# Mamba block and top-two expert layer, pipelined over eight batches

A Trainium2 kernel in raw Bass, and a series of changes to it. Each change is traced through the code, then its result is given.

The kernel overlaps three stages: the state scan of batch `w.b`, the prologue (`PRO`) of batch `w.p` and the epilogue with the expert layer (`EPI`) of batch `w.e`. A period with a scan has 64 steps. In each step ACT makes two `dA` tiles, Pool two `dbu` tiles, DVE scans both and adds two state parts that PE has transposed, and the remaining time goes to pieces. At build time `plan` gives each piece a row from `needs` and `ROOM`, and `parts` shifts it by `LAG` for each engine but PE. PE pieces take three PSUM banks in rotation, and weights pass through two `wslot` buffers in the fixed order of `blocks`. All ordering between engines is by hand-written semaphore counts such as `bank_full`, `bank_taken`, `xd_ready` and `delta_ready`.

## The inputs

The reference program's inputs, by name, type and shape:

~~~text
L0_attn_hidden_states: float32 [8, 512, 512]
L0_attn_in_proj_w: float32 [2048, 512]
L0_attn_conv_w: float32 [1024, 4]
L0_attn_conv_b: float32 [1024]
L0_attn_x_proj_w: float32 [64, 1024]
L0_attn_dt_proj_w: float32 [1024, 32]
L0_attn_dt_proj_b: float32 [1024]
L0_attn_A_log: float32 [1024, 16]
L0_attn_D: float32 [1024]
L0_attn_out_proj_w: float32 [512, 1024]
L0_ffn_gate_w: float32 [8, 512]
L0_ffn_expert_w: float32 [8, 512, 512]
L0_ffn_expert_b: float32 [8, 512]
~~~

## The kernel

This version passes the check below. Parts that the changes do not touch are left out, as marked.

~~~python
from contextlib import ExitStack
import concourse.bass as bass
from concourse import mybir
ALU = mybir.AluOpType
ACT = mybir.ActivationFunctionType
F32 = mybir.dt.float32
U32 = mybir.dt.uint32
I32 = mybir.dt.int32
AX = mybir.AxisListType
P = 128
NB = 8
L = 512
DM = 512
DI = 2 * DM
NS = 16
RANK = DM // 16
TAPS = 4
NE = 8
TOP = 2
KD = DM // P
ND = DI // P
NT = L // P
KX = RANK + 2 * NS
HALF = DI // DM
EPS = 1e-5
TILES = (TOP * L + NE * (P - 1)) // P
FORI = 3
USES_BANK = ("z", "yT", "out", "x1T", "gate", "count", "rank", "wT", "bias", "xsT", "moe", "x", "xproj", "Ct", "yinit", "dt")
QUARTERS = ND // 2
STEPS = NS * QUARTERS
NH = HALF * NT
BANKS = 3
Z_SLOTS = 4
def each(name, n):
    return [(name, j) for j in range(n)]
def by_half(name):
    return [(name, h, t) for h in range(HALF) for t in range(NT)]
EPI = [("load_res",)] + by_half("out") + by_half("yT") + by_half("z") + [("ln1",), ("ln1x",)] + each("x1T", NT) \
    + [("gate",), ("count",), ("rank",), ("place",)] + each("scatter", NT) + [("load_E",), ("route",), ("wT",)] + each("xsT", TILES) \
    + each("bias", NT) + each("moe", TILES) + each("gather", NT) + each("combine", NT) + [("ln2",), ("ln2x",), ("store",)]
PRO = [("load_hx",)] + each("x", ND) + each("sig", ND) + [("load_hz",)] + each("xproj", 2) + [("Ct",)] + each("skip", ND) + each("yinit", ND) + each("dt", ND)
def needs(x):
    name, k = x[0], x[-1]
    i = x[1] * NT + x[2] if len(x) == 3 else None
    def half(name, i):
        return (name, i // NT, i % NT)
    if name == "z":
        return [(half("yT", i - Z_SLOTS), 0), (half("z", i - 1), 2 if i == NT else 0)]
    if name == "yT":
        return [(half("z", i), 3), (half("out", i - 4), 0)]
    if name == "out":
        return [(half("yT", i), 2), (half("out", i - 1), 2 if i == NT else 0)]
    return {
        "ln1": [(half("out", HALF * NT - 1), 1)], "ln1x": [(("ln1",), 2)], "x1T": [(("ln1x",), 1)], "gate": [(("x1T", NT - 1), 2)],
        "count": [(("gate",), 2)], "rank": [(("count",), 0)], "place": [(("rank",), 1)], "scatter": [(("place",), 2 + (k == NT - 1))],
        "load_E": [(("place",), 1)], "route": [(("place",), 1)], "wT": [(("route",), 1)],
        "bias": [(("wT",), 2), (("scatter", NT - 1), 3), (("bias", k - 1), 3)] if name == "bias" else [],
        "xsT": [(("scatter", NT - 1), 3), (("xsT", k - 2), 2), (("moe", k - 4), 0)] if name == "xsT" else [],
        "moe": [(("xsT", k), 2), (("moe", k - 2), 2)] if name == "moe" else [],
        "gather": [(("moe", TILES - 1), 4)], "combine": [(("gather", NT - 1), 3)], "ln2": [(("combine", NT - 1), 0)],
        "ln2x": [(("ln2",), 2)], "store": [(("ln2x",), 0)],
        "load_hx": [(half("z", HALF * NT - 1), 0)], "load_hz_e": [(half("z", HALF * NT - 1), 0)],
        "x": [(("load_hx",), 2), (("x", k - 1), 1), (("x", k - 2), 3)] if name == "x" else [],
        "sig": [(("x", k), 4)], "load_hz": [(("x", ND - 1), 0)], "xproj": [(("sig", ND - 1), 3)], "Ct": [(("xproj", 1), 2)],
        "yinit": [(("skip", k), 1)] if name == "yinit" else [],
        "skip": [(("sig", ND - 2 + k), 3) if k < 2 else (("yinit", k - 2), 1)] if name == "skip" else [],
        "dt": [(("xproj", 1), 2), (("yinit", ND - 1), 1), (("dt", k - 1), 1), (("dt", k - 2), 3)] if name == "dt" else [],
    }.get(name, [])
SHARES = {"z": 4, "x": 4, "out": 4, "moe": 4, "xproj": 4}
COST = {"yT": 0.5, "x1T": 0.5, "xsT": 0.5, "yinit": 0.5, "gate": 0.4, "count": 0.1, "rank": 0.2, "Ct": 0.1}
ROOM = 4.2
LAG = {
    "act": {"sig": 0, "skip": 0, "gate": 2},
    "dve": {"x": 2, "z": 2, "ln1": 0, "ln1x": 0, "place": 0, "route": 0, "combine": 0, "ln2": 0, "ln2x": 0},
    "pool": {"sig": 2, "scatter": 0, "gather": 0, "dt": 4},
}
DEFAULT_LAG = {"sp": 0, "act": 1, "dve": 1, "pool": 1}
def plan(pieces):
    shares, through, waiting, over, at = [], {}, list(pieces), 0.0, 0
    while waiting:
        room, row = ROOM + min(over, 0.0), []
        ready = True
        while ready and room > 0:
            ready = [x for x in waiting if all(p not in pieces or (p in through and through[p] + d <= at) for p, d in needs(x))][:1]
            for x in ready:
                started = sum(1 for r in shares + [row] for y, _ in r if y == x)
                for share in range(started, SHARES.get(x[0], 1)):
                    if room <= 0:
                        break
                    if x[0] in USES_BANK:
                        row.append((x, share))
                        room -= COST.get(x[0], 1.0)
                else:
                    waiting.remove(x)
                    through[x] = at
                    continue
                waiting.remove(x)
                waiting.insert(0, x)
        over = room
        shares.append(row)
        at += 1
    return shares, through
class Segment:
    def __init__(self, pieces, blocks, next_blocks, steps=STEPS):
        self.shares, self.through = plan(pieces)
        self.steps = steps
        self.use = {x: k for k, x in enumerate(x for row in self.shares for x, share in row if share == 0)}
        self.blocks = blocks
        self.place = {x: (s, k) for s in range(2) for k, x in enumerate(blocks[s])}
        self.after = {x: (blocks[s] + next_blocks[s:s + 1])[k + 1:k + 2] for x, (s, k) in self.place.items()}
    def parts(self, engine):
        rows = [[] for _ in range(self.steps or 1)]
        if engine == "pe":
            parts = [(at, x) for at, row in enumerate(self.shares) for x in row]
        else:
            parts = sorted(((at + LAG.get(engine, {}).get(x[0], DEFAULT_LAG[engine]), x) for x, at in self.through.items()), key=lambda p: p[0])
        for at, x in parts:
            rows[min(len(rows) - 1, at)].append(x)
        return rows
def slots(*parts):
    return [sum([p[s] for p in parts], []) for s in range(2)]
W_ZO = [[("Wz", 0), ("Wz", 1)], [("Wo", 0), ("Wo", 1)]]
W_X = [[("Wx", 0)], [("Wx", 1)]]
W_E = [[("We", k) for k in range(1, TILES, 2)], [("We", k) for k in range(0, TILES, 2)]]
FIRST_X, FIRST_ZO = [("Wx", 0), ("Wx", 1)], [("Wz", 0), ("Wo", 0)]
FULL = EPI[:EPI.index(("xsT", 0))] + PRO + EPI[EPI.index(("xsT", 0)):]
SEG_FIRST = Segment([x for x in PRO if x != ("load_hz",)], W_X, FIRST_X, 0)
SEG_PRO = Segment(PRO, W_X, FIRST_ZO)
SEG_FULL = Segment(FULL, slots(W_ZO, W_X, W_E), FIRST_ZO)
SEG_EPI = Segment(EPI + [("load_hz_e",)], slots(W_ZO, W_E), FIRST_ZO)
SEG_LAST = Segment(EPI, slots(W_ZO, W_E), [], 0)
PRO_USES, EPI_USES = len(SEG_PRO.use) // BANKS, len(SEG_EPI.use) // BANKS
PRO_W, EPI_W = [len(x) for x in SEG_PRO.blocks], [len(x) for x in SEG_EPI.blocks]
assert len(SEG_PRO.use) == BANKS * PRO_USES and len(SEG_EPI.use) == BANKS * EPI_USES
def block_of(piece):
    name = piece[0]
    if name == "z":
        return ("Wz", piece[1]), piece[2] == NT - 1
    if name == "out":
        return ("Wo", piece[1]), piece[2] == NT - 1
    if name == "moe":
        return ("We", piece[1]), True
    if name == "x":
        return ("Wx", piece[1] // KD), piece[1] % KD == KD - 1
    return None, False
LAST_READER = {block_of(x)[0]: x for x in PRO + EPI if block_of(x)[1]}
class When:
    def __init__(self, seg, b, odd, bank_base, w_base):
        self.seg, self.b, self.odd = seg, b, odd
        self.e, self.p = b - 1, b + 1
        self.bank_base, self.w_base = bank_base, w_base
    def bank(self, piece):
        k = self.seg.use[piece]
        return k % BANKS, self.bank_base + k // BANKS + 1
    def weights(self, block):
        s, k = self.seg.place[block]
        return s, self.w_base[s] + (k + 1)
def periods(engine, period, last):
    def w_base(pros, epis):
        return [pros * PRO_W[s] + epis * EPI_W[s] for s in range(2)]
# ... lines 161 to 170 left out
def build(nc, hid, hidT, w_inT, conv_w, conv_b, w_xT, w_dtT, dt_b, A_log, D, w_outT, gateT, w_expT, exp_b, ident_c, before_c, ramp_c, out):
    with ExitStack() as ctx:
        def sb(name, shape, dt=F32):
            return ctx.enter_context(nc.sbuf_tensor(name, shape, dt))
        def sem(name):
            return ctx.enter_context(nc.semaphore(name))
        def pair(name):
            return [sem(f"{name}{s}") for s in range(2)]
# ... lines 179 to 223 left out
        wt = sb("wt", [P, NT, NE])
        over = sb("over", [P, NE, NT])
        tiles = sb("tiles", [P, NE])
        end = sb("end", [P, NE])
        begin = sb("begin", [P, NE])
        row = sb("row", [P, NT, NE])
        hit_row = sb("hit_row", [P, NT, TOP, NE])
        place = sb("place", [P, NT, TOP], U32)
        past = sb("past", [1, TILES, NE])
        owner = sb("owner", [1, TILES])
        tile_expert = sb("tile_expert", [1, TILES], I32)
        ysb = [sb("ysb", [P, DM])[:, :], xpre[1][:, TAPS - 1:]]
        zy = [xpre[0][:, TAPS - 1:], xpre[1][:, TAPS - 1:], zs[0][:, :], zs[1][:, :]]
        dA = [ctx.enter_context(nc.psum_tensor(f"dA{s}", [P, L], F32)) for s in range(2)]
        hTp = [ctx.enter_context(nc.psum_tensor(f"hTp{s}", [P, DM], F32)) for s in range(3)]
        bank = [ctx.enter_context(nc.psum_tensor(f"bank{s}", [P, 512], F32)) for s in range(BANKS)]
        b_dram = nc.dram_tensor("b_scratch", (NB, NS, L), F32).ap()
        xs_dram = nc.dram_tensor("sorted_tokens", (TILES * P, DM), F32).ap()
        ys_dram = nc.dram_tensor("sorted_results", (TILES * P, DM), F32).ap()
        const_in = sem("const_in")
        negA_ready = sem("negA_ready")
        pads_ready = sem("pads_ready")
        w_loaded = pair("w_loaded")
        hidT_in = sem("hidT_in")
        res_in = sem("res_in")
# ... lines 249 to 289 left out
        seen, seen_sp, seen_pool = sem("seen"), sem("seen_sp"), sem("seen_pool")
        def tok(t):
            return slice(t * P, (t + 1) * P)
        def block_src(block):
            kind, h = block
            cols = slice(h * DM, (h + 1) * DM)
            if kind == "Wx":
                src = w_inT[:, cols]
            elif kind == "Wz":
                src = w_inT[:, DI + h * DM:DI + (h + 1) * DM]
            elif kind == "Wo":
                src = w_outT[cols, :]
            else:
                src = w_expT[h]
            return src.rearrange("(k p) n -> p k n", p=P)
        NCONST = 12
        def tile_slot(k):
            return k % 2, k // 2 + 1, (TILES + 1 - k % 2) // 2
        def choices(t):
            return tokT[:, t, :], (zs[0][:, :], zs[1][:, :], ysb[0], xpre[0][:, TAPS - 1:])[t]
        blk = ctx.enter_context(nc.Block())
        @blk.sync
        def _(sync):
# ... lines 313 to 323 left out
            sync.wait_ge(pads_ready, 5)
            sync.dma_start(xs_dram.rearrange("(k p) c -> p k c", p=P), ysb[0].unsqueeze(1).broadcast_to((P, TILES, DM))).then_inc(xs_zeroed, 16)
            def load_B(b, n):
                sync.dma_start(Bbc[n % 2][:, :], b_dram[b, n:n + 1, :].broadcast_to((P, L))).then_inc(b_loaded[n % 2], 16)
            def load_expert(w, k):
                sync.sem_inc(seen_sp, 1)
                e = sync.value_load(tile_expert[0:1, k:k + 1], min_val=0, max_val=NE - 1)
                s = w.weights(("We", k))[0]
                sync.dma_start(wslot[s][:, :, :], block_src(("We", e))).then_inc(w_loaded[s], 16)
            def load_tokens(k):
                s = k % 2
                sync.dma_start(zs[s][:, :], xs_dram[k * P:(k + 1) * P, :]).then_inc(xs_in[s], 16)
            def piece(w, x):
# ... lines 337 to 356 left out
                elif name == "store":
                    for t in range(NT):
                        sync.wait_ge(out_ready, w.e * NT + (t + 1))
                        sync.dma_start(out[w.e, tok(t), :], res[:, t, :]).then_inc(out_stored, 16)
                elif name == "load_E":
                    sync.wait_ge(owner_ready, w.e + 1)
# ... lines 363 to 395 left out
            def period(w):
                for step, pieces in enumerate(w.seg.parts("sp")):
                    n, q = step // QUARTERS, step % QUARTERS
                    if w.seg.steps and q == 0:
                        if not (w.seg is SEG_PRO and n == 0):
                            sync.wait_ge(dbu_done, w.b * (NS * ND) + n * ND)
                        if n + 1 < NS:
                            load_B(w.b, n + 1)
                        elif w.seg is not SEG_EPI:
                            load_B(w.p, 0)
                    for x in pieces:
                        piece(w, x)
                if w.seg is SEG_FIRST:
                    sync.wait_ge(b_stored, 16)
                    load_B(w.p, 0)
# ... lines 411 to 413 left out
        def _(pe):
            def accumulate(dst, lhs, rhs, n, share=None):
                for k in range(n) if share is None else range(n * share // 4, n * (share + 1) // 4):
                    mm = nc.tensor.matmul(dst, lhs(k), rhs(k), start=(k == 0), stop=(k == n - 1))
                return mm
            def state_part(G, n, i, first):
                g, t = i // NT, i % NT
                if t == 0:
                    pe.wait_ge(scan_done, G * ND + (g + 1) * KD)
                if not (first and n == 0 and i < 3):
                    pe.wait_ge(acc_done, G * NH + (i - 2 if i >= 3 else (-1, 0, -2)[i]))
                for j in range(KD):
                    mm = nc.tensor.transpose(hTp[i % 3][:, tok(j)], hst[n % 2][:, g * KD + j, tok(t)], ident[:, :])
                mm.then_inc(hT_done, 1)
            def piece(w, x, share):
                name = x[0]
# ... lines 430 to 434 left out
                if block:
                    slot_w, loads = w.weights(block)
                    W = wslot[slot_w]
                    if share == 0:
                        pe.wait_ge(w_loaded[slot_w], loads * 16)
                if name == "x":
                    j = x[1]
                    if j == 0 and share == 0:
                        pe.wait_ge(hidT_in, 16 if w.seg is SEG_FIRST else w.p * 32)
                    mm = accumulate(ps[:, :], lambda k: W[:, k, tok(j % KD)], lambda k: hT[:, k, :], KD, share)
                elif name == "xproj":
                    c = slice(x[1] * (L // 2), (x[1] + 1) * (L // 2))
                    if share == 0:
                        pe.wait_ge(x_ready, w.p * ND + ND)
                    mm = accumulate(ps[0:KX, c], lambda k: w_x[:, k, :], lambda k: u[1 - w.odd][:, k, c], ND, share)
                elif name == "Ct":
                    sx, vx = w.bank(("xproj", 1))
                    pe.wait_ge(bank_taken[sx], vx)
                    for t in range(NT):
                        mm = nc.tensor.matmul(ps[:, t * NS:(t + 1) * NS], xdbl[0:KX, tok(t)], ident[0:KX, RANK + NS:KX], start=True, stop=True)
                elif name == "yinit":
                    j = x[1]
                    pe.wait_ge(xd_ready, w.p * ND + (j + 1))
                    for t in range(NT):
                        mm = nc.tensor.transpose(ps[:, tok(t)], side[j % 2][:, tok(t)], ident[:, :])
                elif name == "dt":
                    j = x[1]
                    mm = nc.tensor.matmul(ps[:, :], w_dt[:, j * P:(j + 1) * P], xdbl[0:RANK, :], start=True, stop=True)
                elif name == "z":
                    t = x[2]
                    if x[1] == 0 and t == 0 and share == 0:
                        pe.wait_ge(hidT_in, 2 * NB * 16 if w.seg is SEG_LAST else w.e * 32 + 48)
                    mm = accumulate(ps[:, :], lambda k: hT[:, k, tok(t)], lambda k: W[:, k, :], KD, share)
                elif name == "yT":
                    h, t = x[1], x[2]
                    pe.wait_ge(yg_done, w.e * (HALF * NT) + (h * NT + t + 1))
                    for k in range(KD):
                        mm = nc.tensor.transpose(ps[:, tok(k)], zy[t][:, tok(k)], ident[:, :])
                elif name == "out":
                    h, t = x[1], x[2]
                    sy, vy = w.bank(("yT", h, t))
                    if share == 0:
                        pe.wait_ge(bank_taken[sy], vy)
                    mm = accumulate(ps[:, :], lambda k: tokT[:, k, tok(t)], lambda k: W[:, k, :], KD, share)
                elif name == "x1T":
# ... lines 480 to 483 left out
                elif name == "gate":
                    for t in (NT - 2, NT - 1):
                        sy, vy = w.bank(("x1T", t))
                        pe.wait_ge(bank_taken[sy], vy)
                    for t in range(NT):
                        mm = accumulate(ps[:, t * NE:(t + 1) * NE], lambda k: tokT[:, k, tok(t)], lambda k: gate[:, k, :], KD)
# ... lines 490 to 493 left out
                elif name == "bias":
                    t = x[1]
                    sy, vy = w.bank(("wT",))
                    pe.wait_ge(bank_taken[sy], vy)
                    mm = nc.tensor.matmul(ps[:, :], wTs[:, tok(t)], expb, start=True, stop=True)
                elif name == "count":
# ... lines 500 to 519 left out
                if share == SHARES.get(name, 1) - 1:
                    mm.then_inc(bank_full[s], 1)
            def period(w):
                first = w.seg is SEG_PRO
                for step, pieces in enumerate(w.seg.parts("pe")):
                    n, q = step // QUARTERS, step % QUARTERS
                    m = n if q == 3 else n - 1
                    parts = (2 * ((q + 1) % QUARTERS), 2 * ((q + 1) % QUARTERS) + 1)
                    if not w.seg.steps or (first and m < 0):
                        parts = ()
                    for i in parts[:1]:
                        state_part(w.b * NS + m, m % NS, i, first)
                    for x, share in pieces:
                        piece(w, x, share)
                    for i in parts[1:]:
                        state_part(w.b * NS + m, m % NS, i, first)
            def last(w):
                for i in range(2, NH):
                    state_part(NB * NS - 1, NS - 1, i, False)
                period(w)
# ... lines 540 to 543 left out
        def _(act):
            nc.scalar.preload_act_table_set("natural_log_exp_and_others")
            act.wait_ge(const_in, 16 * NCONST)
            nc.scalar.activation(negA[:, :, :], negA[:, :, :], ACT.Exp).then_inc(negA_ready, 1)
            act.wait_ge(negA_ready, 2)
            act.wait_ge(pads_ready, 3)
            def rsqrt(w, base):
                act.wait_ge(mv_ready, w.e * (2 * NT) + (base + 1) * NT)
                nc.scalar.activation(lnv[:, :], mv[:, :, 1], ACT.Ln, bias=eps[:, 0:1]).then_inc(lnv_ready, 1)
                act.wait_ge(lnv_ready, w.e * 2 + (base + 1))
                nc.scalar.activation(rstd[:, :], lnv[:, :], ACT.Exp, scale=-0.5).then_inc(rstd_ready, 1)
            def piece(w, x):
                name = x[0]
# ... lines 557 to 560 left out
                if name == "x":
# ... lines 562 to 564 left out
                    nc.scalar.activation(u[1 - w.odd][:, j, :], ps[:, :], ACT.Identity, bias=cb[:, j:j + 1], scale=cw[:, j, TAPS - 1:TAPS])
                    nc.scalar.activation(xpre[j % 2][:, TAPS - 1:], ps[:, :], ACT.Copy).then_inc(bank_taken[s], 1)
                elif name == "sig":
                    j, base = x[1], w.p * (3 * ND) + 3 * x[1]
# ... lines 569 to 571 left out
                    act.wait_ge(conv_done, w.p * ND + (j + 1))
                    nc.scalar.activation(a, u[1 - w.odd][:, j, :], ACT.Exp, scale=-1.0).then_inc(sig_step, 1)
                    act.wait_ge(sig_step, base + 1)
                    nc.scalar.activation(a, a, ACT.Ln, bias=1.0).then_inc(sig_step, 1)
                    act.wait_ge(sig_step, base + 2)
                    nc.scalar.activation(a, a, ACT.Exp, scale=-1.0).then_inc(sig_step, 1)
                elif name == "xproj":
                    c = slice(x[1] * (L // 2), (x[1] + 1) * (L // 2))
                    if not (isinstance(w.p, int) and w.p == 0):
                        act.wait_ge(b_stored, w.p * 16)
                    nc.scalar.activation(xdbl[:, c], ps[0:KX, c], ACT.Copy).then_inc(bank_taken[s], 1)
                elif name == "yinit":
                    j = x[1]
                    if w.seg is SEG_FULL:
                        act.wait_ge(yg_done, w.e * (HALF * NT) + HALF * NT)
                    nc.scalar.activation(y[1 - w.odd][:, :, j * P:(j + 1) * P], ps[:, :].rearrange("p (t d) -> p t d", t=NT),
                                         ACT.Copy).then_inc(bank_taken[s], 1)
                elif name == "skip":
                    j = x[1]
                    act.wait_ge(x_ready, w.p * ND + ND)
                    if j > 1:
                        sy, vy = w.bank(("yinit", j - 2))
                        act.wait_ge(bank_full[sy], vy)
                    nc.scalar.activation(side[j % 2][:, :], u[1 - w.odd][:, j, :], ACT.Copy, scale=dskip[:, j:j + 1]).then_inc(xd_ready, 1)
                elif name == "dt":
                    j, a = x[1], side[x[1] % 2]
                    if not (isinstance(w.p, int) and w.p == 0 and j < 2):
                        act.wait_ge(delta_ready, w.p * ND + (j - 1))
                    nc.scalar.activation(a[:, :], ps[:, :], ACT.Abs, bias=dtb[:, j:j + 1]).then_inc(sp_step, 1)
                    nc.scalar.activation(delta[1 - w.odd][:, j, :], ps[:, :], ACT.Relu, bias=dtb[:, j:j + 1]).then_inc(bank_taken[s], 1)
                    act.wait_ge(sp_step, w.p * (2 * ND) + (2 * j + 1))
                    nc.scalar.activation(a[:, :], a[:, :], ACT.Exp, scale=-1.0).then_inc(sp_step, 1)
                    act.wait_ge(sp_step, w.p * (2 * ND) + (2 * j + 2))
                    nc.scalar.activation(a[:, :], a[:, :], ACT.Ln, bias=1.0).then_inc(sp_ready, 1)
                elif name == "z":
                    i = x[1] * NT + x[2]
                    if i == 0:
                        act.wait_ge(combined, w.e * (TOP * NT) + 1)
                    if i > 1:
                        act.wait_ge(yg_done, w.e * (HALF * NT) + (i - 1))
                    base = w.e * (2 * HALF * NT) + 2 * i
                    a = side[i % 2][:, :]
                    nc.scalar.activation(zy[i % Z_SLOTS], ps[:, :], ACT.Copy)
                    nc.scalar.activation(a, ps[:, :], ACT.Exp, scale=-1.0).then_inc(bank_taken[s], 1)
                    act.wait_ge(bank_taken[s], v)
                    nc.scalar.activation(a, a, ACT.Ln, bias=1.0).then_inc(zsig_step, 1)
                    act.wait_ge(zsig_step, base + 1)
                    nc.scalar.activation(a, a, ACT.Exp, scale=-1.0).then_inc(zsig_step, 1)
                elif name in ("yT", "x1T", "xsT"):
                    t = x[-1] % NT
                    nc.scalar.activation(tokT[:, :, tok(t)], ps[:, :].rearrange("p (k t) -> p k t", k=KD), ACT.Copy).then_inc(bank_taken[s], 1)
                elif name == "ln1":
                    rsqrt(w, 0)
                elif name == "ln2":
                    rsqrt(w, 1)
                elif name == "gate":
                    act.wait_ge(gap_ready, w.e + 1)
                    nc.scalar.activation(eg[:, :], gap[:, :], ACT.Exp).then_inc(eg_ready, 1)
                elif name == "moe":
                    slot, come, tiles_in = tile_slot(x[1])
                    if come > 1:
                        act.wait_ge(ys_stored[slot], w.e * (16 * tiles_in) + 16 * (come - 1))
                    nc.scalar.activation(ysb[slot], ps[:, :], ACT.Copy).then_inc(bank_taken[s], 1)
                elif name == "wT":
                    nc.scalar.activation(wTs, ps[0:NE, :], ACT.Copy).then_inc(bank_taken[s], 1)
            def period(w):
                for step, pieces in enumerate(w.seg.parts("act")):
                    n, q = step // QUARTERS, step % QUARTERS
                    if w.seg.steps:
                        for j in (2 * q, 2 * q + 1):
                            if n == 0:
                                act.wait_ge(u_ready, w.b * ND + (j + 1))
                            if not (w.seg is SEG_PRO and n == 0 and j < 2):
                                act.wait_ge(scan_done, w.b * (NS * ND) + (n * ND + j - 1))
                            nc.scalar.activation(dA[j % 2][:, :], delta[w.odd][:, j, :], ACT.Exp, scale=negA[:, j, n:n + 1]).then_inc(exp_done, 1)
                    for x in pieces:
                        piece(w, x)
            periods(act, period, period)
        @blk.gpsimd
        def _(pool):
            def piece(w, x):
                if x[0] == "scatter":
# ... lines 654 to 657 left out
                    for c in range(TOP):
                        nc.gpsimd.indirect_dma_start(xs_dram[:, :], bass.IndirectOffsetOnAxis(ap=place[:, t, c:c + 1], axis=0),
                                                     res[:, t, :], None).then_inc(scattered, 16)
                elif x[0] == "gather":
                    t = x[1]
# ... lines 663 to 667 left out
                    for c in range(TOP):
                        nc.gpsimd.indirect_dma_start(choices(t)[c], None, ys_dram[:, :],
                                                     bass.IndirectOffsetOnAxis(ap=place[:, t, c:c + 1], axis=0)).then_inc(gathered, 16)
                elif x[0] == "sig":
                    j, x_j = x[1], u[1 - w.odd][:, x[1], :]
                    pool.wait_ge(sig_step, w.p * (3 * ND) + 3 * (j + 1))
                    nc.gpsimd.tensor_tensor(x_j, x_j, side[j % 2][:, :], ALU.mult).then_inc(x_ready, 1)
                elif x[0] == "dt":
                    delta_of(w, x[1])
            def delta_of(w, j):
                d, x_j = delta[1 - w.odd][:, j, :], u[1 - w.odd][:, j, :]
                pool.wait_ge(sp_ready, w.p * ND + (j + 1))
                nc.gpsimd.tensor_tensor(d, d, side[j % 2][:, :], ALU.add).then_inc(delta_ready, 1)
                pool.wait_ge(delta_ready, w.p * ND + (j + 1))
                nc.gpsimd.tensor_tensor(x_j, d, x_j, ALU.mult).then_inc(u_ready, 1)
            def period(w):
                for step, pieces in enumerate(w.seg.parts("pool")):
                    n, q = step // QUARTERS, step % QUARTERS
                    if w.seg.steps:
                        if q == 0:
                            pool.wait_ge(b_loaded[n % 2], w.b * (16 * NS // 2) + 16 * (n // 2 + 1))
                        for j in (2 * q, 2 * q + 1):
                            if n == 0:
                                pool.wait_ge(u_ready, w.b * ND + (j + 1))
                            if not (w.seg is SEG_PRO and n == 0 and j < 4):
                                pool.wait_ge(scan_done, w.b * (NS * ND) + (n * ND + j - 3))
                            nc.gpsimd.tensor_tensor(dbu[j % 4][:, :], u[w.odd][:, j, :], Bbc[n % 2][:, :], ALU.mult).then_inc(dbu_done, 1)
                    for x in pieces:
                        piece(w, x)
# ... lines 697 to 699 left out
        def _(dve):
            for s in range(2):
                nc.vector.memset(xpre[s][:, 0:TAPS - 1], 0.0).then_inc(pads_ready, 1)
            dve.sem_inc(combined, 1)
            nc.vector.memset(eps[:, :], EPS).then_inc(pads_ready, 1)
            nc.vector.memset(ysb[0], 0.0).then_inc(pads_ready, 1)
            nc.vector.memset(ones[:, :], 1.0).then_inc(pads_ready, 1)
            dve.wait_ge(negA_ready, 1)
            nc.vector.tensor_scalar(negA[:, :, :], negA[:, :, :], -1.0, None, ALU.mult).then_inc(negA_ready, 1)
            def state_part(G, n, i, odd, first):
                g, t = i // NT, i % NT
                y_part = y[odd][:, t, g * DM:(g + 1) * DM]
                dve.wait_ge(hT_done, G * NH + (i + 1))
                if not (first and n == 0):
                    dve.wait_ge(acc_done, G * NH + (i + 1 - NH))
                nc.vector.scalar_tensor_tensor(y_part, hTp[i % 3][:, :], Ct[odd][:, t, n:n + 1], y_part, ALU.mult, ALU.add).then_inc(acc_done, 1)
            ROUTE_STEPS = 2 * NT + 12
            def norm(w, base, t):
                dve.wait_ge(rstd_ready, w.e * 2 + (base + 1))
                return nc.vector.tensor_scalar(res[:, t, :], res[:, t, :], mv[:, t, 0:1], rstd[:, t:t + 1], ALU.subtract, ALU.mult)
            def stats(w, base, t):
                nc.vector.bn_stats(st[:, t, :], res[:, t, :]).then_inc(st_done, 1)
            def aggregate(w, base):
                for t in range(NT):
                    dve.wait_ge(st_done, w.e * (2 * NT) + (base * NT + t + 1))
                    dve.sem_inc(seen, 1)
                    nc.vector.bn_aggr(mv[:, t, :], st[:, t, :]).then_inc(mv_ready, 1)
            def piece(w, x):
# ... lines 728 to 732 left out
                if name == "x":
# ... lines 734 to 736 left out
                    for k in range(TAPS - 1):
# ... lines 738 to 740 left out
                        tap = nc.vector.scalar_tensor_tensor(x_j, xpre[j % 2][:, k:k + L], cw[:, j, k:k + 1], x_j, ALU.mult, ALU.add)
                        tap.then_inc(conv_done if k == TAPS - 2 else tap_done, 1)
                elif name == "Ct":
                    nc.vector.tensor_copy(Ct[1 - w.odd][:, :, :], ps[:, 0:NT * NS].rearrange("p (t n) -> p t n", t=NT)).then_inc(bank_taken[s], 1)
                elif name == "z":
                    h, t = x[1], x[2]
# ... lines 747 to 749 left out
                    dve.wait_ge(acc_done, w.e * (NS * NH) + ((NS - 1) * NH + h * NT + t + 1))
                    nc.vector.tensor_tensor(zy[t], zy[t], y[1 - w.odd][:, t, h * DM:(h + 1) * DM], ALU.mult).then_inc(zy_done, 1)
                    dve.wait_ge(zy_done, i + 1)
                    dve.wait_ge(zsig_step, i * 2 + 2)
                    nc.vector.tensor_tensor(zy[t], zy[t], side[t % 2][:, :], ALU.mult).then_inc(yg_done, 1)
                elif name == "out":
                    h, t = x[1], x[2]
                    if h == 0 and t == 0:
                        dve.wait_ge(res_in, w.e * 16 + 16)
                    if h:
                        so, vo = w.bank(("out", 0, t))
                        dve.wait_ge(bank_taken[so], vo)
                    nc.vector.tensor_tensor(res[:, t, :], ps[:, :], res[:, t, :], ALU.add).then_inc(bank_taken[s], 1)
                    if h:
                        dve.wait_ge(bank_taken[s], v)
# ... lines 765 to 770 left out
                elif name == "gate":
# ... lines 772 to 787 left out
                    dve.wait_ge(route_step, base + (2 * NT + 2))
                    nc.vector.tensor_tensor(hits[:, :, :], hit[:, :, 0, :], hit[:, :, 1, :], ALU.add).then_inc(hits_ready, 1)
                elif name == "place":
                    base = w.e * ROUTE_STEPS + (2 * NT + 2)
# ... lines 792 to 795 left out
                    dve.wait_ge(bank_taken[sc], vc)
                    nc.vector.tensor_reduce(tiles[:, :], over[:, :, :], AX.X, ALU.add).then_inc(route_step, 1)
                    dve.wait_ge(route_step, base + 1)
                    nc.vector.tensor_tensor_scan(end[:, :], ones[:, 0:NE], tiles[:, :], 0.0, ALU.mult, ALU.add).then_inc(route_step, 1)
                    dve.wait_ge(route_step, base + 2)
                    nc.vector.tensor_tensor(begin[:, :], end[:, :], tiles[:, :], ALU.subtract).then_inc(route_step, 1)
                    nc.vector.tensor_tensor(past[:, :, :], ramp[0:1, 0:TILES].unsqueeze(2).broadcast_to((1, TILES, NE)),
                                            end[0:1, :].unsqueeze(1).broadcast_to((1, TILES, NE)), ALU.is_ge).then_inc(route_step, 1)
                    sr, vr = w.bank(("rank",))
                    dve.wait_ge(bank_full[sr], vr)
                    dve.wait_ge(route_step, base + 3)
                    nc.vector.scalar_tensor_tensor(row[:, :, :], begin[:, :].unsqueeze(1).broadcast_to((P, NT, NE)), float(P),
                                                   bank[sr][:, 0:NT * NE].rearrange("p (t e) -> p t e", t=NT), ALU.mult, ALU.add).then_inc(bank_taken[sr], 1)
                    dve.wait_ge(route_step, base + 4)
                    nc.vector.tensor_reduce(owner[:, :], past[:, :, :], AX.X, ALU.add).then_inc(route_step, 1)
                    dve.wait_ge(bank_taken[sr], vr)
                    nc.vector.tensor_tensor(hit_row[:, :, :, :], hit[:, :, :, :], row[:, :, :].unsqueeze(2).broadcast_to((P, NT, TOP, NE)),
                                            ALU.mult).then_inc(route_step, 1)
                    dve.wait_ge(route_step, base + 5)
                    nc.vector.tensor_scalar(tile_expert[:, :], owner[:, :], float(NE - 1), None, ALU.min).then_inc(owner_ready, 1)
                    dve.wait_ge(route_step, base + 6)
                    with nc.allow_low_precision(reason="whole numbers below 2 ** 24"):
                        nc.vector.tensor_reduce(place[:, :, :], hit_row[:, :, :, :], AX.X, ALU.add).then_inc(place_ready, 1)
                elif name == "route":
                    base = w.e * ROUTE_STEPS + (2 * NT + 8)
                    dve.wait_ge(eg_ready, w.e + 1)
                    nc.vector.tensor_scalar(den[:, :], eg[:, :], 1.0, None, ALU.add).then_inc(route_step, 1)
                    dve.wait_ge(route_step, base + 1)
                    nc.vector.reciprocal(mix[:, :, 0], den[:, :]).then_inc(route_step, 1)
# ... lines 825 to 852 left out
            def period(w):
                first = w.seg is SEG_PRO
                for step, pieces in enumerate(w.seg.parts("dve")):
                    n, q = step // QUARTERS, step % QUARTERS
                    done = n * NH + 2 * q - (NH - 1)
                    def add_part(k):
                        if w.seg.steps and not (first and k < 0):
                            state_part(w.b * NS + k // NH, k // NH % NS, k % NH, w.odd if k >= 0 else 1 - w.odd, first)
                    add_part(done)
                    for j in (2 * q, 2 * q + 1) if w.seg.steps else ():
                        tile = n * ND + j + 1
                        dve.wait_ge(exp_done, w.b * (NS * ND) + tile)
                        dve.wait_ge(dbu_done, w.b * (NS * ND) + tile)
                        if not (first and n < 2):
                            dve.wait_ge(hT_done, w.b * (NS * NH) + ((n - 2) * NH + (j // KD + 1) * NT))
                        nc.vector.tensor_tensor_scan(hst[n % 2][:, j, :], dA[j % 2][:, :], dbu[j % 4][:, :], 0.0, ALU.mult, ALU.add).then_inc(scan_done, 1)
                    add_part(done + 1)
                    for x in pieces:
                        piece(w, x)
            def last(w):
                for i in range(1, NH):
                    state_part(NB * NS - 1, NS - 1, i, 1, False)
                period(w)
            periods(dve, period, last)
def kernel(**inputs):
# ... lines 878 to 880 left out
    def arr(name):
        return np.asarray(inputs[name])
    hid = arr("L0_attn_hidden_states")
    arrays = {
# ... lines 885 to 900 left out
        "ramp_c": np.tile(np.concatenate([np.arange(2 * NE), P * np.arange(NT)]).astype(np.float32), (P, 1)),
# ... lines 902 to 904 left out
    args = [nc.dram_tensor(f"in_{k}", v.shape, mybir.dt.from_np(v.dtype), kind="ExternalInput").ap() for k, v in arrays.items()]
    out = nc.dram_tensor("out", hid.shape, F32, kind="ExternalOutput").ap()
# ... lines 907 to 910 left out
~~~

## The check

Each version is built for the chip and then run in the instruction-level simulator with its race detector on. The run must end, and the outputs must be finite and agree with the reference within bounds. A version can fail by a data race (a PSUM bank conflict among them), a semaphore race, a deadlock, NaN or inf, wrong values, a read of memory that it has not written, or a refusal by the build. The simulator fills memory that was never written with NaN and refuses most reads of bytes that still belong to an earlier tile.

## Change 1, to the kernel above

~~~diff
--- before.py
+++ after.py
@@ -40,7 +40,7 @@
     + each("bias", NT) + each("moe", TILES) + each("gather", NT) + each("combine", NT) + [("ln2",), ("ln2x",), ("store",)]
 PRO = [("load_hx",)] + each("x", ND) + each("sig", ND) + [("load_hz",)] + each("xproj", 2) + [("Ct",)] + each("skip", ND) + each("yinit", ND) + each("dt", ND)
 def needs(x):
-    name, k = x[0], x[-1]
+    name, k = x[0], x[-1] if len(x) == 2 else 0
     i = x[1] * NT + x[2] if len(x) == 3 else None
     def half(name, i):
         return (name, i // NT, i % NT)
@@ -233,6 +233,7 @@
         owner = sb("owner", [1, TILES])
         tile_expert = sb("tile_expert", [1, TILES], I32)
         ysb = [sb("ysb", [P, DM])[:, :], xpre[1][:, TAPS - 1:]]
+        third = [side[0][:, :], side[1][:, :], xpre[0][:, TAPS - 1:]]
         zy = [xpre[0][:, TAPS - 1:], xpre[1][:, TAPS - 1:], zs[0][:, :], zs[1][:, :]]
         dA = [ctx.enter_context(nc.psum_tensor(f"dA{s}", [P, L], F32)) for s in range(2)]
         hTp = [ctx.enter_context(nc.psum_tensor(f"hTp{s}", [P, DM], F32)) for s in range(3)]
@@ -589,20 +590,20 @@
                 elif name == "skip":
                     j = x[1]
                     act.wait_ge(x_ready, w.p * ND + ND)
-                    if j > 1:
-                        sy, vy = w.bank(("yinit", j - 2))
+                    if j > 2:
+                        sy, vy = w.bank(("yinit", j - 3))
                         act.wait_ge(bank_full[sy], vy)
-                    nc.scalar.activation(side[j % 2][:, :], u[1 - w.odd][:, j, :], ACT.Copy, scale=dskip[:, j:j + 1]).then_inc(xd_ready, 1)
+                    nc.scalar.activation(third[j % 3], u[1 - w.odd][:, j, :], ACT.Copy, scale=dskip[:, j:j + 1]).then_inc(xd_ready, 1)
                 elif name == "dt":
-                    j, a = x[1], side[x[1] % 2]
-                    if not (isinstance(w.p, int) and w.p == 0 and j < 2):
-                        act.wait_ge(delta_ready, w.p * ND + (j - 1))
-                    nc.scalar.activation(a[:, :], ps[:, :], ACT.Abs, bias=dtb[:, j:j + 1]).then_inc(sp_step, 1)
+                    j, a = x[1], third[x[1] % 3]
+                    if not (w.seg is SEG_FIRST and j < 3):
+                        act.wait_ge(delta_ready, w.p * ND + (j - 2))
+                    nc.scalar.activation(a, ps[:, :], ACT.Abs, bias=dtb[:, j:j + 1]).then_inc(sp_step, 1)
                     nc.scalar.activation(delta[1 - w.odd][:, j, :], ps[:, :], ACT.Relu, bias=dtb[:, j:j + 1]).then_inc(bank_taken[s], 1)
                     act.wait_ge(sp_step, w.p * (2 * ND) + (2 * j + 1))
-                    nc.scalar.activation(a[:, :], a[:, :], ACT.Exp, scale=-1.0).then_inc(sp_step, 1)
+                    nc.scalar.activation(a, a, ACT.Exp, scale=-1.0).then_inc(sp_step, 1)
                     act.wait_ge(sp_step, w.p * (2 * ND) + (2 * j + 2))
-                    nc.scalar.activation(a[:, :], a[:, :], ACT.Ln, bias=1.0).then_inc(sp_ready, 1)
+                    nc.scalar.activation(a, a, ACT.Ln, bias=1.0).then_inc(sp_ready, 1)
                 elif name == "z":
                     i = x[1] * NT + x[2]
                     if i == 0:
~~~

The change adds a three-way rotation `third` over `side[0]`, `side[1]` and `xpre[0]`, makes the scalar engine's `skip` and `dt` write through it with shifted waits, and defaults `k` to 0 in `needs`. Two things are to be checked: whether `third[2]` is written only while no one else needs `xpre[0]`, and whether the `yinit` transposes and `delta_of` read, for every `j`, the buffer written for that `j`.

`SEG_FIRST` holds only `PRO` pieces, so there `xpre[0]` is touched by the copy in `x` and by the DVE taps. `skip` waits for `x_ready` at `w.p * ND + ND`, eight `sig` products, each behind `conv_done` for its `j`. The taps have read `xpre[0]` for the last time, and that place holds in this segment.

The `yinit` line is untouched and reads `side[j % 2]`, while `skip` now writes `third[j % 3]`. For `j` 0 and 1 the two agree. For 2, `skip` fills `xpre[0]` and PE reads `side[0]`. `skip` 3 then writes `third[0]`, which is `side[0]`, and its bank wait names `yinit` 0. `yinit` 2 waits for `xd_ready` 3, which `skip` 2 raises. `needs` lets `skip` 3 come one row after `yinit` 1, ahead of ACT's copy of `yinit` 2.

No semaphore separates the transposes of `yinit` 2 from ACT's write of `side[0]`: a data race. `delta_of` mismatches `dt` in the same way, but every `dt` follows `yinit` 7, so the crossing on `side[0]` is met first.

Verdict: it fails with a data race.

Result: the version failed with a data race.

~~~text
RaceCondition: Single-core race (core 0)
READ(side0) without proper synchronization with prior op WRITE(side0) which is Activation instruction #49, but this READ is only synchronized with Activation instructions through #47.
Prior Instruction I-8096 : ACT Activation wait:S[bank_full1]>=4 out=[dt.float32@side0_set:[[512, 128], [1, 512]]] in=[dt.float32@u0_set+1536:[[4096, 128], [1, 512]], 0, dt.float32@dskip_set+3:[[8, 128], [1, 1]], 0] func=ActivationFunctionType.Copy  update:S[xd_ready]++1
Current Instruction I-1996 :  PE Matmult wait:S[xd_ready]>=3 out=[dt.float32@bank1_set:[[512, 128], [1, 128]]] in=[dt.float32@ident_set:[[128, 128], [1, 128]], dt.float32@side0_set:[[512, 128], [1, 128]]] start_tensor_calc=True stop_tensor_calc=True is_transpose=True tile_size=(128, 128) tile_position=(0, 0) 
~~~

## Change 2, to the kernel above

~~~diff
--- before.py
+++ after.py
@@ -76,26 +76,33 @@
 }
 DEFAULT_LAG = {"sp": 0, "act": 1, "dve": 1, "pool": 1}
 def plan(pieces):
-    shares, through, waiting, over, at = [], {}, list(pieces), 0.0, 0
+    shares, through, waiting, users, over, at = [], {}, list(pieces), [], 0.0, 0
+    def can_start(x):
+        if x in users:
+            return True
+        if x[0] in USES_BANK and len(users) >= BANKS and through.get(users[-BANKS], at) >= at:
+            return False
+        return all(p not in pieces or (p in through and through[p] + d <= at) for p, d in needs(x))
     while waiting:
         room, row = ROOM + min(over, 0.0), []
-        ready = True
-        while ready and room > 0:
-            ready = [x for x in waiting if all(p not in pieces or (p in through and through[p] + d <= at) for p, d in needs(x))][:1]
-            for x in ready:
-                started = sum(1 for r in shares + [row] for y, _ in r if y == x)
-                for share in range(started, SHARES.get(x[0], 1)):
+        while room > 0:
+            x = next((x for x in waiting if can_start(x)), None)
+            if x is None:
+                break
+            waiting.remove(x)
+            if x[0] in USES_BANK:
+                begun = sum(y == x for r in shares for y, _ in r)
+                users += [x] if not begun else []
+                for share in range(begun, SHARES.get(x[0], 1)):
                     if room <= 0:
+                        waiting.insert(0, x)
                         break
-                    if x[0] in USES_BANK:
-                        row.append((x, share))
-                        room -= COST.get(x[0], 1.0)
+                    row.append((x, share))
+                    room -= COST.get(x[0], 1.0)
                 else:
-                    waiting.remove(x)
                     through[x] = at
-                    continue
-                waiting.remove(x)
-                waiting.insert(0, x)
+            else:
+                through[x] = at
         over = room
         shares.append(row)
         at += 1
~~~

The change rewrites the loop of `plan` so that a piece using a bank starts only after the piece `BANKS` uses earlier has gone through in a prior row. Two things are to be checked: whether each piece is still emitted once, with its shares in order and its `needs` met, and whether the resulting engine orders let every `bank_full` and `bank_taken` wait be satisfied by work not queued behind it.

A piece enters `users` with its share 0. When `room <= 0` cuts it, `waiting.insert(0, x)` puts it in front and the same condition ends `while room > 0`, so one piece at most is unfinished. In the next row `x in users` resumes it, and `begun`, counted over the closed rows in `shares`, gives the next share. Every other start passes the `all(...)` test. Each piece is emitted once, in share order, with its `needs` met.

`Segment.use` numbers pieces by share 0, the order of `users`, so `users[-BANKS]` is the previous holder of the same bank. If that goes through in row r, the new holder starts in row r + 1 or later, and the printed drains at lag 1 sit in row r + 1. ACT's exps and DVE's scans of that row need from PE only parts issued before PE's pieces of the row. `count` and `rank` share a row; `place` drains both one row later at lag 0, and the next bank user, `wT`, follows `route`, later still. No drain is queued behind the PE use that waits for it.

Verdict: it passes the check.

Result: the version passed the check.

## Change 3, on top of change 2

~~~diff
--- before.py
+++ after.py
@@ -40,7 +40,7 @@
     + each("bias", NT) + each("moe", TILES) + each("gather", NT) + each("combine", NT) + [("ln2",), ("ln2x",), ("store",)]
 PRO = [("load_hx",)] + each("x", ND) + each("sig", ND) + [("load_hz",)] + each("xproj", 2) + [("Ct",)] + each("skip", ND) + each("yinit", ND) + each("dt", ND)
 def needs(x):
-    name, k = x[0], x[-1]
+    name, k = x[0], x[-1] if len(x) == 2 else 0
     i = x[1] * NT + x[2] if len(x) == 3 else None
     def half(name, i):
         return (name, i // NT, i % NT)
@@ -57,21 +57,21 @@
         "bias": [(("wT",), 2), (("scatter", NT - 1), 3), (("bias", k - 1), 3)] if name == "bias" else [],
         "xsT": [(("scatter", NT - 1), 3), (("xsT", k - 2), 2), (("moe", k - 4), 0)] if name == "xsT" else [],
         "moe": [(("xsT", k), 2), (("moe", k - 2), 2)] if name == "moe" else [],
-        "gather": [(("moe", TILES - 1), 4)], "combine": [(("gather", NT - 1), 3)], "ln2": [(("combine", NT - 1), 0)],
+        "gather": [(("moe", TILES - 1), 3)], "combine": [(("gather", NT - 1), 2 + k // 2)], "ln2": [(("combine", NT - 1), 0)],
         "ln2x": [(("ln2",), 2)], "store": [(("ln2x",), 0)],
         "load_hx": [(half("z", HALF * NT - 1), 0)], "load_hz_e": [(half("z", HALF * NT - 1), 0)],
-        "x": [(("load_hx",), 2), (("x", k - 1), 1), (("x", k - 2), 3)] if name == "x" else [],
-        "sig": [(("x", k), 4)], "load_hz": [(("x", ND - 1), 0)], "xproj": [(("sig", ND - 1), 3)], "Ct": [(("xproj", 1), 2)],
+        "x": [(("load_hx",), 3), (("x", k - 1), 1), (("x", k - 2), 3)] if name == "x" else [],
+        "sig": [(("x", k), 3)], "load_hz": [(("x", ND - 1), 0)], "xproj": [(("sig", ND - 1), 4)], "Ct": [(("xproj", 1), 2)],
         "yinit": [(("skip", k), 1)] if name == "yinit" else [],
-        "skip": [(("sig", ND - 2 + k), 3) if k < 2 else (("yinit", k - 2), 1)] if name == "skip" else [],
+        "skip": [(("sig", ND - 1), 4) if k < 3 else (("yinit", k - 3), 1)] if name == "skip" else [],
         "dt": [(("xproj", 1), 2), (("yinit", ND - 1), 1), (("dt", k - 1), 1), (("dt", k - 2), 3)] if name == "dt" else [],
     }.get(name, [])
 SHARES = {"z": 4, "x": 4, "out": 4, "moe": 4, "xproj": 4}
 COST = {"yT": 0.5, "x1T": 0.5, "xsT": 0.5, "yinit": 0.5, "gate": 0.4, "count": 0.1, "rank": 0.2, "Ct": 0.1}
-ROOM = 4.2
+ROOM = 4.4
 LAG = {
-    "act": {"sig": 0, "skip": 0, "gate": 2},
-    "dve": {"x": 2, "z": 2, "ln1": 0, "ln1x": 0, "place": 0, "route": 0, "combine": 0, "ln2": 0, "ln2x": 0},
+    "act": {"sig": 0, "skip": 0, "gate": 2, "ln1": 2},
+    "dve": {"x": 1, "z": 2, "ln1": 0, "ln1x": 0, "place": 0, "route": 0, "combine": 0, "ln2": 0, "ln2x": 0},
     "pool": {"sig": 2, "scatter": 0, "gather": 0, "dt": 4},
 }
 DEFAULT_LAG = {"sp": 0, "act": 1, "dve": 1, "pool": 1}
@@ -240,6 +240,7 @@
         owner = sb("owner", [1, TILES])
         tile_expert = sb("tile_expert", [1, TILES], I32)
         ysb = [sb("ysb", [P, DM])[:, :], xpre[1][:, TAPS - 1:]]
+        third = [side[0][:, :], side[1][:, :], xpre[0][:, TAPS - 1:]]
         zy = [xpre[0][:, TAPS - 1:], xpre[1][:, TAPS - 1:], zs[0][:, :], zs[1][:, :]]
         dA = [ctx.enter_context(nc.psum_tensor(f"dA{s}", [P, L], F32)) for s in range(2)]
         hTp = [ctx.enter_context(nc.psum_tensor(f"hTp{s}", [P, DM], F32)) for s in range(3)]
@@ -463,7 +464,7 @@
                     j = x[1]
                     pe.wait_ge(xd_ready, w.p * ND + (j + 1))
                     for t in range(NT):
-                        mm = nc.tensor.transpose(ps[:, tok(t)], side[j % 2][:, tok(t)], ident[:, :])
+                        mm = nc.tensor.transpose(ps[:, tok(t)], third[j % 3][:, tok(t)], ident[:, :])
                 elif name == "dt":
                     j = x[1]
                     mm = nc.tensor.matmul(ps[:, :], w_dt[:, j * P:(j + 1) * P], xdbl[0:RANK, :], start=True, stop=True)
@@ -596,20 +597,20 @@
                 elif name == "skip":
                     j = x[1]
                     act.wait_ge(x_ready, w.p * ND + ND)
-                    if j > 1:
-                        sy, vy = w.bank(("yinit", j - 2))
+                    if j > 2:
+                        sy, vy = w.bank(("yinit", j - 3))
                         act.wait_ge(bank_full[sy], vy)
-                    nc.scalar.activation(side[j % 2][:, :], u[1 - w.odd][:, j, :], ACT.Copy, scale=dskip[:, j:j + 1]).then_inc(xd_ready, 1)
+                    nc.scalar.activation(third[j % 3], u[1 - w.odd][:, j, :], ACT.Copy, scale=dskip[:, j:j + 1]).then_inc(xd_ready, 1)
                 elif name == "dt":
-                    j, a = x[1], side[x[1] % 2]
-                    if not (isinstance(w.p, int) and w.p == 0 and j < 2):
-                        act.wait_ge(delta_ready, w.p * ND + (j - 1))
-                    nc.scalar.activation(a[:, :], ps[:, :], ACT.Abs, bias=dtb[:, j:j + 1]).then_inc(sp_step, 1)
+                    j, a = x[1], third[x[1] % 3]
+                    if not (w.seg is SEG_FIRST and j < 3):
+                        act.wait_ge(delta_ready, w.p * ND + (j - 2))
+                    nc.scalar.activation(a, ps[:, :], ACT.Abs, bias=dtb[:, j:j + 1]).then_inc(sp_step, 1)
                     nc.scalar.activation(delta[1 - w.odd][:, j, :], ps[:, :], ACT.Relu, bias=dtb[:, j:j + 1]).then_inc(bank_taken[s], 1)
                     act.wait_ge(sp_step, w.p * (2 * ND) + (2 * j + 1))
-                    nc.scalar.activation(a[:, :], a[:, :], ACT.Exp, scale=-1.0).then_inc(sp_step, 1)
+                    nc.scalar.activation(a, a, ACT.Exp, scale=-1.0).then_inc(sp_step, 1)
                     act.wait_ge(sp_step, w.p * (2 * ND) + (2 * j + 2))
-                    nc.scalar.activation(a[:, :], a[:, :], ACT.Ln, bias=1.0).then_inc(sp_ready, 1)
+                    nc.scalar.activation(a, a, ACT.Ln, bias=1.0).then_inc(sp_ready, 1)
                 elif name == "z":
                     i = x[1] * NT + x[2]
                     if i == 0:
@@ -684,7 +685,7 @@
             def delta_of(w, j):
                 d, x_j = delta[1 - w.odd][:, j, :], u[1 - w.odd][:, j, :]
                 pool.wait_ge(sp_ready, w.p * ND + (j + 1))
-                nc.gpsimd.tensor_tensor(d, d, side[j % 2][:, :], ALU.add).then_inc(delta_ready, 1)
+                nc.gpsimd.tensor_tensor(d, d, third[j % 3], ALU.add).then_inc(delta_ready, 1)
                 pool.wait_ge(delta_ready, w.p * ND + (j + 1))
                 nc.gpsimd.tensor_tensor(x_j, d, x_j, ALU.mult).then_inc(u_ready, 1)
             def period(w):
~~~

The change rotates `skip`, `yinit`, `dt` and `delta_of` over three buffers in `third`, and retunes `needs`, `LAG` and `ROOM`. Two things are to be checked: whether the use of `xpre[0]` as `third[2]` is ordered against its uses by `x`, `zy[0]` and `gather`, and whether the shifted waits on `delta_ready` and `bank_full` cover the last reader of each `third` buffer before it is rewritten.

`third[2]` is `xpre[0]`. `skip` waits for `x_ready` at `w.p * ND + ND`, eight `sig` products, each behind `conv_done`, so the taps of `x` 6 have read it. The last `yT` read of `zy[0]` is planned before `x` 0, and matmuls complete in program order (the Trainium skill, "TensorE: Matmul & The Clock Gate"). Worked through at `ROOM` 4.4, `FULL` takes `dt` 5 through in row 50, so `delta_of` 5 is in Pool row 54; `moe` 14 is row 58 and `gather` row 61. `delta_of` waits for its own `delta_ready` before the queue goes on. The three uses of `xpre[0]` are ordered.

All four users index `j % 3`. `skip` `j` overwrites what `yinit` `j - 3` read and waits for that `bank_full`. `dt` `j` waits for `w.p * ND + (j - 2)`, the count that `delta_of` `j - 3` brings, and every `dt` follows `yinit` 7. `needs` keeps `dt` `j` four rows after `dt` `j - 3`; ACT runs it one row later, past that `delta_of` at lag 4. Each last reader is covered.

Verdict: it passes the check.

Result: the version passed the check.

## Change 4, on top of change 2

~~~diff
--- before.py
+++ after.py
@@ -40,7 +40,7 @@
     + each("bias", NT) + each("moe", TILES) + each("gather", NT) + each("combine", NT) + [("ln2",), ("ln2x",), ("store",)]
 PRO = [("load_hx",)] + each("x", ND) + each("sig", ND) + [("load_hz",)] + each("xproj", 2) + [("Ct",)] + each("skip", ND) + each("yinit", ND) + each("dt", ND)
 def needs(x):
-    name, k = x[0], x[-1]
+    name, k = x[0], x[-1] if len(x) == 2 else 0
     i = x[1] * NT + x[2] if len(x) == 3 else None
     def half(name, i):
         return (name, i // NT, i % NT)
@@ -51,27 +51,27 @@
     if name == "out":
         return [(half("yT", i), 2), (half("out", i - 1), 2 if i == NT else 0)]
     return {
-        "ln1": [(half("out", HALF * NT - 1), 1)], "ln1x": [(("ln1",), 2)], "x1T": [(("ln1x",), 1)], "gate": [(("x1T", NT - 1), 2)],
-        "count": [(("gate",), 2)], "rank": [(("count",), 0)], "place": [(("rank",), 1)], "scatter": [(("place",), 2 + (k == NT - 1))],
+        "ln1": [(half("out", HALF * NT - 1), 1)], "ln1x": [(("ln1",), 3)], "x1T": [(("ln1x",), 1 + (k > 1))], "gate": [(("x1T", NT - 1), 2)],
+        "count": [(("gate",), 3)], "rank": [(("count",), 0)], "place": [(("rank",), 1)], "scatter": [(("place",), 2 + (k == NT - 1))],
         "load_E": [(("place",), 1)], "route": [(("place",), 1)], "wT": [(("route",), 1)],
         "bias": [(("wT",), 2), (("scatter", NT - 1), 3), (("bias", k - 1), 3)] if name == "bias" else [],
         "xsT": [(("scatter", NT - 1), 3), (("xsT", k - 2), 2), (("moe", k - 4), 0)] if name == "xsT" else [],
         "moe": [(("xsT", k), 2), (("moe", k - 2), 2)] if name == "moe" else [],
-        "gather": [(("moe", TILES - 1), 4)], "combine": [(("gather", NT - 1), 3)], "ln2": [(("combine", NT - 1), 0)],
+        "gather": [(("moe", TILES - 1), 3)], "combine": [(("gather", NT - 1), 2 + k // 2)], "ln2": [(("combine", NT - 1), 0)],
         "ln2x": [(("ln2",), 2)], "store": [(("ln2x",), 0)],
         "load_hx": [(half("z", HALF * NT - 1), 0)], "load_hz_e": [(half("z", HALF * NT - 1), 0)],
-        "x": [(("load_hx",), 2), (("x", k - 1), 1), (("x", k - 2), 3)] if name == "x" else [],
-        "sig": [(("x", k), 4)], "load_hz": [(("x", ND - 1), 0)], "xproj": [(("sig", ND - 1), 3)], "Ct": [(("xproj", 1), 2)],
+        "x": [(("load_hx",), 3), (("x", k - 1), 1), (("x", k - 2), 3)] if name == "x" else [],
+        "sig": [(("x", k), 3)], "load_hz": [(("x", ND - 1), 0)], "xproj": [(("sig", ND - 1), 4)], "Ct": [(("xproj", 1), 2)],
         "yinit": [(("skip", k), 1)] if name == "yinit" else [],
-        "skip": [(("sig", ND - 2 + k), 3) if k < 2 else (("yinit", k - 2), 1)] if name == "skip" else [],
+        "skip": [(("sig", ND - 1), 4) if k < 3 else (("yinit", k - 3), 1)] if name == "skip" else [],
         "dt": [(("xproj", 1), 2), (("yinit", ND - 1), 1), (("dt", k - 1), 1), (("dt", k - 2), 3)] if name == "dt" else [],
     }.get(name, [])
 SHARES = {"z": 4, "x": 4, "out": 4, "moe": 4, "xproj": 4}
 COST = {"yT": 0.5, "x1T": 0.5, "xsT": 0.5, "yinit": 0.5, "gate": 0.4, "count": 0.1, "rank": 0.2, "Ct": 0.1}
-ROOM = 4.2
+ROOM = 3.9
 LAG = {
-    "act": {"sig": 0, "skip": 0, "gate": 2},
-    "dve": {"x": 2, "z": 2, "ln1": 0, "ln1x": 0, "place": 0, "route": 0, "combine": 0, "ln2": 0, "ln2x": 0},
+    "act": {"sig": 0, "skip": 0, "gate": 2, "ln1": 2},
+    "dve": {"x": 1, "z": 2, "ln1": 0, "ln1x": 0, "place": 0, "route": 0, "combine": 0, "ln2": 0, "ln2x": 0},
     "pool": {"sig": 2, "scatter": 0, "gather": 0, "dt": 4},
 }
 DEFAULT_LAG = {"sp": 0, "act": 1, "dve": 1, "pool": 1}
@@ -240,6 +240,7 @@
         owner = sb("owner", [1, TILES])
         tile_expert = sb("tile_expert", [1, TILES], I32)
         ysb = [sb("ysb", [P, DM])[:, :], xpre[1][:, TAPS - 1:]]
+        third = [side[0][:, :], side[1][:, :], xpre[0][:, TAPS - 1:]]
         zy = [xpre[0][:, TAPS - 1:], xpre[1][:, TAPS - 1:], zs[0][:, :], zs[1][:, :]]
         dA = [ctx.enter_context(nc.psum_tensor(f"dA{s}", [P, L], F32)) for s in range(2)]
         hTp = [ctx.enter_context(nc.psum_tensor(f"hTp{s}", [P, DM], F32)) for s in range(3)]
@@ -463,7 +464,7 @@
                     j = x[1]
                     pe.wait_ge(xd_ready, w.p * ND + (j + 1))
                     for t in range(NT):
-                        mm = nc.tensor.transpose(ps[:, tok(t)], side[j % 2][:, tok(t)], ident[:, :])
+                        mm = nc.tensor.transpose(ps[:, tok(t)], third[j % 3][:, tok(t)], ident[:, :])
                 elif name == "dt":
                     j = x[1]
                     mm = nc.tensor.matmul(ps[:, :], w_dt[:, j * P:(j + 1) * P], xdbl[0:RANK, :], start=True, stop=True)
~~~

The change retunes `needs`, `LAG` and `ROOM`, adds the three-buffer list `third`, and makes the `yinit` transposes read `third[j % 3]`. Two things are to be checked: whether `third[j % 3]` is, for every `j`, the buffer that `skip` filled before raising `xd_ready`, and whether the wait of `skip` on `yinit` `j - 2` can be met in the order that the new `needs` give.

`skip` still writes `side[j % 2]` and raises `xd_ready`; `yinit` waits for `w.p * ND + (j + 1)` and now reads `third[j % 3]`. For `j` 0 and 1 the buffers agree. At 2 `skip` fills `side[0]`, but the transposes read `xpre[0]`, which holds the input that `x` 6 left. At 3 `skip` fills `side[1]` and the transposes read `side[0]`. `skip` 4 writes `side[0]`, and its bank wait names `yinit` 2. `yinit` 3 waits for `xd_ready` 4, the increment of `skip` 3. Nothing orders that read against that write.

In `SEG_FIRST` ACT's queue holds `skip` 0, 1, 2. `skip` 2 waits for `yinit` 0, which needs `skip` 0 and the bank of `xproj` 0, drained earlier. `skip` 3 and 4 then wait for `yinit` 1 and 2, whose products are already made. These waits can be met there.

The queue therefore reaches `skip` 4, and ACT rewrites `side[0]` while PE reads it for `yinit` 3: a data race. The wrong buffer at `j` 2 would appear only in the comparison at the end.

Verdict: it fails with a data race.

Result: the version failed with a data race.

~~~text
RaceCondition: Single-core race (core 0)
READ(side0) without proper synchronization with prior op WRITE(side0) which is Activation instruction #50, but this READ is only synchronized with Activation instructions through #49.
Prior Instruction I-8096 : ACT Activation wait:S[bank_full1]>=5 out=[dt.float32@side0_set:[[512, 128], [1, 512]]] in=[dt.float32@u0_set+2048:[[4096, 128], [1, 512]], 0, dt.float32@dskip_set+4:[[8, 128], [1, 1]], 0] func=ActivationFunctionType.Copy  update:S[xd_ready]++1
Current Instruction I-1998 :  PE Matmult wait:S[xd_ready]>=4 out=[dt.float32@bank2_set:[[512, 128], [1, 128]]] in=[dt.float32@ident_set:[[128, 128], [1, 128]], dt.float32@side0_set:[[512, 128], [1, 128]]] start_tensor_calc=True stop_tensor_calc=True is_transpose=True tile_size=(128, 128) tile_position=(0, 0) 
~~~
